# A change to a kernel

A Trainium2 kernel in raw Bass. Each change is traced through the code before it is run; then its result is given, and at the end why.

## The inputs

From the reference program:

~~~python
kernel_name = 'mk_flamingo_gated_d2_seqx_r4_308b7f'
~~~

The reference program's inputs, by name, type and shape:

~~~text
x: float32 [4, 512, 512]
ctx_1024: float32 [4, 512, 256]
fside_BxSx2_0: float32 [4, 512, 2]
g_xattn: float32 [2]
g_ffn: float32 [2]
L0_xattn_in_proj_w: float32 [512, 256]
L0_xattn_conv_w: float32 [512, 1, 4]
L0_xattn_conv_b: float32 [512]
L0_xattn_x_proj_w: float32 [48, 512]
L0_xattn_dt_proj_w: float32 [512, 16]
L0_xattn_dt_proj_b: float32 [512]
L0_xattn_A_log: float32 [512, 16]
L0_xattn_D: float32 [512]
L0_ffn_gate_w: float32 [512, 16]
L0_ffn_expert_bias: float32 [16]
L0_ffn_shared_gate_w: float32 [512, 256]
L0_ffn_shared_up_w: float32 [512, 256]
L0_ffn_shared_down_w: float32 [256, 512]
L0_ffn_experts_gate_up: float32 [16, 512, 512]
L0_ffn_experts_down: float32 [16, 256, 512]
L1_xattn_Wq: float32 [512, 512]
L1_xattn_Wkv: float32 [256, 1024]
L1_xattn_Wout: float32 [512, 512]
L1_xattn_bout: float32 [512]
L1_ffn_w1: float32 [2048, 512]
L1_ffn_w2: float32 [512, 2048]
~~~

## The kernel

This version passes the check below. Parts that the changes do not touch are left out, as marked.

~~~python
from contextlib import ExitStack
import numpy as np
import concourse.bass as bass
from concourse import mybir
F32 = mybir.dt.float32
BF16 = mybir.dt.bfloat16
I32 = mybir.dt.int32
U32 = mybir.dt.uint32
U8 = mybir.dt.uint8
ALU = mybir.AluOpType
ACT = mybir.ActivationFunctionType
AX = mybir.AxisListType
P = 128
B, L, D = 4, 512, 512
DC = 256
T = B * L
NT = T // P
# ... lines 18 to 27 left out
def mamba(nc, x_sb, ident, tg, a, bc_dram):
    JOBS = 2 * E4
    STEPS = NS // 4
    with ExitStack() as ctx:
# ... lines 32 to 65 left out
        py = [ctx.enter_context(nc.psum_tensor(f"m_y{i}", [P, L], F32)) for i in range(E4)]
# ... lines 67 to 111 left out
        def _(sp):
# ... lines 113 to 128 left out
            for b in range(B):
# ... lines 130 to 136 left out
                def load_chunk(b, k, i, first):
# ... lines 138 to 141 left out
                    for m in range(2):
                        src = bc_dram[b, m * NS:(m + 1) * NS].rearrange("(s k) l -> s k l", k=2)[
                            bass.ds(i * 2 + k, 1)].partition_broadcast(P) if False else \
                            bc_dram[b:b + 1, bass.ds(i * 4 + m * NS + k * 2, 2), :].rearrange(
                                "o k l -> o (k l)").partition_broadcast(P)
                        sp.dma_start(bch[:, k, m].rearrange("p s l -> p (s l)"), src).then_inc(s_bc[k], 16)
                if b == 0:
                    load_chunk(b, 0, 0, True)
                    load_chunk(b, 1, 0, True)
                    with sp.Fori(1, STEPS) as i:
                        for k in range(2):
                            load_chunk(b, k, i, False)
                else:
                    with sp.Fori(0, STEPS) as i:
# ... lines 156 to 158 left out
        def _(pool):
# ... lines 160 to 173 left out
            def step(b, i):
                for k in range(2):
                    pool.wait_ge(s_bc[k], (i + b * STEPS) * 32 + 32)
                    for et in range(E4):
                        n = (i + b * STEPS) * JOBS + k * E4 + et
                        if not (b == 0 and isinstance(i, int) and i == 0 and k == 0 and et < 2):
                            pool.wait_ge(s_scan, n - 1)
                        pool.tensor_tensor(dBu[:, et % 2], bch[:, k, 0],
                                           dtu[:, b % 2, et].unsqueeze(1).broadcast_to([P, 2, L]),
                                           ALU.mult).then_inc(s_dbu, 1)
            prep_a(0)
            prep_b(0)
            for b in range(B):
                if b == 0:
                    pool.wait_ge(s_dtu, 1)
                    step(b, 0)
                    with pool.Fori(1, 2) as i:
                        step(b, i)
                else:
                    pool.wait_ge(s_dtu, b + 1)
                    with pool.Fori(0, 2) as i:
# ... lines 195 to 197 left out
                with pool.Fori(2, STEPS) as i:
# ... lines 199 to 202 left out
        def _(act):
# ... lines 204 to 246 left out
            def step(b, i):
                for k in range(2):
                    for et in range(E4):
                        n = (i + b * STEPS) * JOBS + k * E4 + et
                        if not (b == 0 and isinstance(i, int) and i == 0 and k == 0 and et < 2):
                            act.wait_ge(s_scan, n - 1)
                        for m in range(2):
                            last = act.activation(dA[:, et % 2, m, 1:L], dt[:, b % 2, et, 1:L], ACT.Exp,
                                                  scale=negA[:, bass.ds(i * 4 + (et * NS + k * 2 + m), 1)])
                        last.then_inc(s_dA, 1)
# ... lines 257 to 260 left out
            for b in range(B):
                act.wait_ge(s_dt, b + 1)
                if b == 0:
                    step(b, 0)
                    with act.Fori(1, 2) as i:
                        step(b, i)
                else:
                    with act.Fori(0, 2) as i:
# ... lines 269 to 271 left out
                with act.Fori(2, STEPS) as i:
# ... lines 273 to 276 left out
        def _(dve):
# ... lines 278 to 339 left out
            def step(b, i):
                jobs = [(k, et) for k in range(2) for et in range(E4)]
                scan(b, i, *jobs[0])
                for m in range(1, JOBS):
                    scan(b, i, *jobs[m])
                    terms(b, i, *jobs[m - 1])
                terms(b, i, *jobs[-1])
# ... lines 347 to 362 left out
            for b in range(B):
                if b == 0:
                    step(b, 0)
                    with dve.Fori(1, 2) as i:
                        step(b, i)
                else:
                    with dve.Fori(0, 2) as i:
# ... lines 370 to 372 left out
                with dve.Fori(2, STEPS) as i:
# ... lines 374 to 378 left out
        def _(pe):
# ... lines 380 to 412 left out
            def step(b, i):
                for k in range(2):
                    for et in range(E4):
                        n = (i + b * STEPS) * JOBS + k * E4 + et
                        pe.wait_ge(s_hc, n + 1)
                        for m in range(2):
                            last = pe.matmul(py[et][:], ident[:], hc[:, et % 2, m], start=False, stop=True,
                                             skip_group_check=True)
                        last.then_inc(s_y, 1)
# ... lines 422 to 424 left out
            for b in range(B):
# ... lines 426 to 430 left out
                with pe.Fori(0, 2) as i:
# ... lines 432 to 434 left out
                with pe.Fori(2, STEPS) as i:
# ... lines 436 to 445 left out
NE = 16
F = 256
KF = F // P
ST = 2 * NT + NE - 1
RING = 4
def moe(nc, x_sb, ident, tg, a, xg_dram, yg_dram, s_zero):
    with ExitStack() as ctx:
# ... lines 453 to 462 left out
        w_gate = sb("w_gate", [P, KD, NE])
        bias = sb("bias", [P, NE])
# ... lines 465 to 468 left out
        ws2 = sb("ws2", [P, KF, D])
        w1 = sb("w1", [P, RING, KD, 2 * F])
        w2 = sb("w2", [P, RING, KF, D])
# ... lines 472 to 477 left out
        score = sb("score", [P, NT, NE])
        biased = sb("biased", [P, NT, NE])
# ... lines 480 to 482 left out
        onehot = sb("onehot", [P, 2, NT, NE])
        member = sb("member", [P, NT, NE], BF16)
        tot = sb("tot", [P, NT, NE])
        cum = sb("cum", [P, NT + 1, NE])
        cnt = sb("cnt", [P, 4, NE])
        cnti = sb("cnti", [P, 2, NE], I32)
        pos = sb("pos", [P, NT, NE])
        prod = sb("prod", [P, 4, NT, NE])
# ... lines 491 to 495 left out
        over = sb("over", [P, ST + 1, NE])
        ejf = sb("ejf", [P, ST + 1])
        ej = sb("ej", [P, 2, ST + 1], I32)
        ends = sb("ends", [P, NE], I32)
# ... lines 500 to 504 left out
        prt = ctx.enter_context(nc.psum_tensor("e_rt", [P, 2, NT, NE], F32))
# ... lines 506 to 517 left out
        s_ej = sem("tile_experts")
# ... lines 519 to 527 left out
        s_wl = [sem(f"expert_loaded{i}") for i in range(RING)]
# ... lines 529 to 534 left out
        def _(sp):
# ... lines 536 to 539 left out
            sp.dma_start(ws1[:, :, 0:F], a["sh_gate"].rearrange("(k p) e -> p k e", p=P)).then_inc(s_w, 16)
            sp.dma_start(ws1[:, :, F:2 * F], a["sh_up"].rearrange("(k p) e -> p k e", p=P)).then_inc(s_w, 16)
            sp.dma_start(ws2[:], a["sh_down"].rearrange("(k p) e -> p k e", p=P)).then_inc(s_w, 16)
            def load_expert(e, r):
                sp.dma_start(w1[:, r], a["ex_gu"][bass.ds(e, 1)].rearrange("o (k p) f -> p (o k) f", p=P))\
                    .then_inc(s_wl[r], 16)
                sp.dma_start(w2[:, r], a["ex_dn"][bass.ds(e, 1)].rearrange("o (k p) f -> p (o k) f", p=P))\
                    .then_inc(s_wl[r], 16)
            def ready(r, turn):
                sp.wait_ge(s_wl[r], turn * 32)
                sp.sem_inc(s_wr, 1)
            for r in range(RING):
                load_expert(r, r)
            for r in range(RING):
                ready(r, 1)
            sp.wait_ge(s_ej, 2)
            with sp.Fori(1, NE // RING) as i:
                for r in range(RING):
                    sp.wait_ge(s_y, sp.value_load(ends[0:1, bass.ds(i * RING + (r - RING), 1)], min_val=NT,
                                                  max_val=NT + ST))
                    load_expert(i * RING + r, r)
                    if r >= 1:
                        ready(r - 1, i + 1)
                ready(RING - 1, i + 1)
        @block.gpsimd
        def _(pool):
            pool.wait_ge(s_slot, 1)
            pool.wait_ge(s_zero, 16)
            for k in range(2):
                for t in range(NT):
                    pool.indirect_dma_start(xg_dram.rearrange("j p d -> (j p) d"),
                                            bass.IndirectOffsetOnAxis(ap=slot[:, k, t:t + 1], axis=0),
                                            xn[:, t, :], None).then_inc(s_sct, 16)
            def store(j, par):
                pool.wait_ge(s_yc, j + 1 + NT)
                pool.dma_start(yg_dram[bass.ds(j, 1)].rearrange("o p d -> (o p) d"), yo[:, par])\
                    .then_inc(s_yst[par], 16)
            with pool.Fori(0, ST // 2) as i:
                for par in range(2):
                    store(i * 2 + par, par)
            store(ST - 1, 0)
            pool.wait_ge(s_yst[0], 16 * (ST - ST // 2))
            pool.wait_ge(s_yst[1], 16 * (ST // 2))
            for t in range(NT):
                if t >= 2:
                    pool.wait_ge(s_cmb, 2 * (t - 1))
                for k in range(2):
                    pool.indirect_dma_start(yk[:, t % 2, k, :], None, yg_dram.rearrange("j p d -> (j p) d"),
                                            bass.IndirectOffsetOnAxis(ap=slot[:, k, t:t + 1], axis=0))\
                        .then_inc(s_gat[t % 2], 16)
        def silu_step(act, n, par):
            act.wait_ge(s_gu, n + 1)
            act.activation(sg[:, par], pgu[par][:, 0:F], ACT.Silu).then_inc(s_sg, 1)
        @block.scalar
        def _(act):
            act.wait_ge(s_ln, LN_VAR)
            act.activation(rstd[:], rstd[:], ACT.Sqrt).then_inc(s_sd, 1)
            act.wait_ge(s_ln, LN_READY)
            for t in range(NT):
                act.activation(xn[:, t], x_sb[:, t], ACT.Identity, scale=rstd[:, t:t + 1], bias=nmr[:, t:t + 1])\
                    .then_inc(s_xn, 1)
            act.wait_ge(s_lg, 1)
            act.activation(score[:], prt[:, 0], ACT.Sigmoid).then_inc(s_sc, 1)
            for t in range(NT):
                if t >= 2:
                    act.wait_ge(s_hm, t - 1)
                silu_step(act, t, t % 2)
            def load(j, par):
                act.dma_start(xg[:, par], xg_dram[bass.ds(j, 1)].rearrange("o p d -> (o p) d"))\
                    .then_inc(s_ld[par], 16)
            def tile(j, par, more=True):
                act.wait_ge(s_xt, NT + 1 + j)
                act.wait_ge(s_gu, NT + j - 1)
                act.activation(xgT[:, par], pxt[par][:], ACT.Copy).then_inc(s_xtc, 1)
                if more:
                    load(j + 2, par)
            def silu(j, par):
                act.wait_ge(s_hm, NT + j - 1)
                silu_step(act, NT + j, par)
            act.wait_ge(s_sct, 16 * 2 * NT)
# ... lines 620 to 636 stand in the diff
            for t in range(NT):
                dve.bn_stats(stats[:, t], x_sb[:, t]).then_inc(s_ln, 1)
            dve.wait_ge(s_ln, NT)
            for t in range(NT):
                dve.bn_aggr(mv[:, t], stats[:, t]).then_inc(s_ln, 1)
            dve.wait_ge(s_ln, 2 * NT)
            dve.tensor_scalar(rstd[:], mv[:, :, 1], EPS, None, ALU.add).then_inc(s_ln, 1)
            dve.wait_ge(s_sd, 1)
            dve.reciprocal(rstd[:], rstd[:]).then_inc(s_ln, 1)
            dve.wait_ge(s_ln, LN_RSTD)
            dve.scalar_tensor_tensor(nmr[:], mv[:, :, 0], -1.0, rstd[:], ALU.mult, ALU.mult).then_inc(s_ln, 1)
            dve.wait_ge(s_w, 16 * 7)
            dve.tensor_copy(tri[:, 0], lower[:]).then_inc(s_tri, 1)
            dve.memset(tri[:, 1], 1.0).then_inc(s_tri, 1)
            for t in range(NT):
                dve.wait_ge(s_xt, t + 1)
                dve.tensor_copy(xnT[:, :, t * P:(t + 1) * P], pxt[t % 2][:]).then_inc(s_xtc, 1)
            step = [0]
            def done(ins):
                step[0] += 1
                ins.then_inc(s_r, 1)
                dve.wait_ge(s_r, step[0])
            dve.wait_ge(s_sc, 1)
            done(dve.tensor_tensor(biased[:], score[:], bias[:].unsqueeze(1).broadcast_to([P, NT, NE]), ALU.add))
            for t in range(NT):
                last = dve.max(top8[:, t], biased[:, t])
            done(last)
            for t in range(NT):
                last = dve.max_index(idx8[:, t], top8[:, t], biased[:, t])
            done(last)
            done(dve.tensor_copy(idxf[:], idx8[:, :, 0:2]))
            for k in range(2):
                last = dve.tensor_tensor(onehot[:, k], iota[:, 0:NE].unsqueeze(1).broadcast_to([P, NT, NE]),
                                         idxf[:, :, k:k + 1].broadcast_to([P, NT, NE]), ALU.is_equal)
            done(last)
            done(dve.tensor_tensor(member[:], onehot[:, 0], onehot[:, 1], ALU.add))
            dve.wait_ge(s_cnt, 1)
            dve.memset(cum[:, 0], 0.0)
            done(dve.tensor_copy(tot[:], prt[:, 1]))
            for t in range(NT):
                done(dve.tensor_tensor(cum[:, t + 1], cum[:, t], tot[:, t], ALU.add))
            done(dve.tensor_scalar(cnti[:, 0], cum[:, NT], float(P - 1), None, ALU.add))
            done(dve.tensor_scalar(cnti[:, 1], cnti[:, 0], 7, None, ALU.logical_shift_right))
            done(dve.tensor_copy(cnt[:, 0], cnti[:, 1]))
            done(dve.memset(cnt[:, 3], 1.0))
            done(dve.tensor_tensor_scan(cnt[:, 1], cnt[:, 3], cnt[:, 0], 0.0, ALU.mult, ALU.add))
            done(dve.tensor_tensor(cnt[:, 2], cnt[:, 1], cnt[:, 0], ALU.subtract))
            done(dve.tensor_scalar(cnt[:, 2], cnt[:, 2], float(P), None, ALU.mult))
            done(dve.tensor_tensor(over[:], iota[:, 0:ST + 1].unsqueeze(2).broadcast_to([P, ST + 1, NE]),
                                   cnt[:, 1].unsqueeze(1).broadcast_to([P, ST + 1, NE]), ALU.is_ge))
            done(dve.tensor_reduce(ejf[:], over[:], AX.X, ALU.add))
            done(dve.tensor_scalar(ej[:, 0], ejf[:], float(NE - 1), None, ALU.min))
            dve.tensor_scalar(ej[:, 1], ej[:, 0], RING - 1, None, ALU.bitwise_and).then_inc(s_ej, 1)
            dve.tensor_scalar(ends[:], cnt[:, 1], float(NT), None, ALU.add).then_inc(s_ej, 1)
            done(dve.tensor_tensor(pos[:], prt[:, 0], cum[:, 0:NT], ALU.add))
            done(dve.tensor_tensor(pos[:], pos[:], cnt[:, 2].unsqueeze(1).broadcast_to([P, NT, NE]), ALU.add))
            for k in range(2):
                dve.tensor_tensor(prod[:, k], onehot[:, k], pos[:], ALU.mult)
                last = dve.tensor_tensor(prod[:, 2 + k], onehot[:, k], score[:], ALU.mult)
            done(last)
            for k in range(2):
                dve.tensor_reduce(slotf[:, k], prod[:, k], AX.X, ALU.add)
                last = dve.tensor_reduce(sk[:, k], prod[:, 2 + k], AX.X, ALU.add)
            done(last)
            dve.tensor_copy(slot[:], slotf[:]).then_inc(s_slot, 1)
            done(dve.tensor_tensor(den[:], sk[:, 0], sk[:, 1], ALU.add))
            done(dve.tensor_scalar(den[:], den[:], 1e-20, None, ALU.add))
            done(dve.reciprocal(den[:], den[:]))
            for k in range(2):
                last = dve.scalar_tensor_tensor(wk[:, k], sk[:, k], tg[:, 0:1], den[:], ALU.mult, ALU.mult)
            done(last)
            def hidden(n, par):
                dve.wait_ge(s_sg, n + 1)
                if not (isinstance(n, int) and n < 2):
                    dve.wait_ge(s_ht, n - 1)
                dve.tensor_tensor(hm[:, par], sg[:, par], pgu[par][:, F:2 * F], ALU.mult).then_inc(s_hm, 1)
            def hidden_copy(n, par):
                dve.wait_ge(s_ht, n + 1)
                if not (isinstance(n, int) and n < 2):
                    dve.wait_ge(s_y, n - 1)
                dve.tensor_copy(hT[:, par], pht[:, 2 * par:2 * par + 2]).then_inc(s_htc, 1)
            def shared_out(t):
                dve.wait_ge(s_y, t + 1)
                dve.scalar_tensor_tensor(x_sb[:, t], pyo[t % 2][:], tg[:, 0:1], x_sb[:, t], ALU.mult, ALU.add)\
                    .then_inc(s_yc, 1)
            def routed_out(j, par):
                dve.wait_ge(s_y, NT + j + 1)
                if not (isinstance(j, int) and j < 2):
                    dve.wait_ge(s_yst[par], (j // 2 if isinstance(j, int) else j // 2) * 16)
                dve.tensor_copy(yo[:, par], pyo[par][:]).then_inc(s_yc, 1)
            hidden(0, 0)
            for t in range(1, NT):
                hidden_copy(t - 1, (t - 1) % 2)
                hidden(t, t % 2)
                shared_out(t - 1)
            hidden_copy(NT - 1, 1)
            shared_out(NT - 1)
            def step_dve(i2, m, first=False):
                j = i2 + m
                hidden_copy(NT + j - 1, (m - 1) % 2)
                hidden(NT + j, m % 2)
                dve.wait_ge(s_y, NT + j)
                if not first:
                    dve.wait_ge(s_yst[(m - 1) % 2], i2 * 8 + ((m - 1) // 2) * 16)
                dve.tensor_copy(yo[:, (m - 1) % 2], pyo[(m - 1) % 2][:]).then_inc(s_yc, 1)
            hidden(NT, 0)
            step_dve(0, 1, True)
            step_dve(0, 2, True)
            with dve.Fori(1, ST // 2) as i:
                step_dve(i * 2, 1)
                step_dve(i * 2, 2)
            hidden_copy(NT + ST - 1, 0)
            dve.wait_ge(s_y, NT + ST)
            dve.wait_ge(s_yst[0], 16 * (ST // 2))
            dve.tensor_copy(yo[:, 0], pyo[0][:]).then_inc(s_yc, 1)
            for t in range(NT):
                dve.wait_ge(s_gat[t % 2], 32 * (t // 2 + 1))
                for k in range(2):
                    if k == 1:
                        dve.wait_ge(s_cmb, 2 * t + 1)
                    dve.scalar_tensor_tensor(x_sb[:, t], yk[:, t % 2, k], wk[:, k, t:t + 1], x_sb[:, t],
                                             ALU.mult, ALU.add).then_inc(s_cmb, 1)
        def logits_tile(pe, t):
            pe.wait_ge(s_xtc, t + 1)
            for k in range(KD):
                last = pe.matmul(prt[:, 0, t], xnT[:, k, t * P:(t + 1) * P], w_gate[:, k], start=(k == 0),
                                 stop=(k == KD - 1))
            return last
        @block.tensor
        def _(pe):
            pe.wait_ge(s_w, 16 * 7)
            for t in range(NT):
                pe.wait_ge(s_xn, t + 1)
                if t >= 2:
                    pe.wait_ge(s_xtc, t - 1)
                for k in range(KD):
                    last = pe.transpose(pxt[t % 2][:, k], xn[:, t, k * P:(k + 1) * P], ident[:])
                last.then_inc(s_xt, 1)
                if t >= 1:
                    logits_tile(pe, t - 1)
            logits_tile(pe, NT - 1).then_inc(s_lg, 1)
            def up(n, lhs, rhs, par):
                if not (isinstance(n, int) and n < 2):
                    pe.wait_ge(s_hm, n - 1)
                for k in range(KD):
                    last = pe.matmul(pgu[par][:], lhs(k), rhs(k), start=(k == 0), stop=(k == KD - 1))
                last.then_inc(s_gu, 1)
            def turn(n, par):
                pe.wait_ge(s_hm, n + 1)
                if not (isinstance(n, int) and n < 2):
                    pe.wait_ge(s_htc, n)
                for k in range(KF):
                    last = pe.transpose(pht[:, 2 * par + k], hm[:, par, k * P:(k + 1) * P], ident[:])
                last.then_inc(s_ht, 1)
            def down(n, rhs, par):
                pe.wait_ge(s_htc, n + 1)
                if not (isinstance(n, int) and n < 2):
                    pe.wait_ge(s_yc, n - 1)
                for k in range(KF):
                    last = pe.matmul(pyo[par][:], hT[:, par, k], rhs(k), start=(k == 0), stop=(k == KF - 1))
                last.then_inc(s_y, 1)
            def shared_up(t):
# ... lines 799 to 817 stand in the diff
                if not (isinstance(j, int) and j < 2):
                    pe.wait_ge(s_xtc, NT + j - 1)
# ... lines 820 to 852 stand in the diff
SCALE = HD ** -0.5
TURN_HIGH = 6.28125
TURN_LOW = float(2 * np.pi - TURN_HIGH)
TWO_PI = float(2 * np.pi)
SIN_MAX = 3.1415925
MAGIC = 12582912.0
VW = HD + 1
def attention_inputs(nc, x_sb, ident, a, qk_dram, v_dram):
    ITEMS = 2 * KD
    N = B * ITEMS
    with ExitStack() as ctx:
        def sb(name, shape, dt=F32):
            return ctx.enter_context(nc.sbuf_tensor("q_" + name, shape, dt))
        def sem(name):
            return ctx.enter_context(nc.semaphore("q_" + name))
        stats = sb("stats", [P, NT, 6])
        mv = sb("mv", [P, NT, 2])
        rstd = sb("rstd", [P, NT])
        nmr = sb("nmr", [P, NT])
        xn = sb("xn", [P, 2, D])
        xnT = sb("xnT", [P, KD, T])
        ctxT = sb("ctxT", [P, KC, T])
        wq = sb("wq", [P, KD, D])
        wkv = sb("wkv", [P, KC, 2 * D])
        posT = sb("posT", [2, T])
        freq = sb("freq", [2, P])
        swap = sb("swap", [P, P])
        sign = sb("sign", [P, 1])
        ang = sb("ang", [P, 2, T])
        turns = sb("turns", [P, 2, T])
        qs = sb("qs", [P, 4, L])
        t1 = sb("t1", [P, 4, L])
        t2 = sb("t2", [P, 4, L])
        qr = sb("qr", [P, 4, L])
        r1 = sb("r1", [P, 4, L])
        parts = sb("parts", [P, 4, 3, L], BF16)
        va = sb("va", [P, 2, NH, VW])
        pxt = [ctx.enter_context(nc.psum_tensor(f"q_xt{i}", [P, KD, P], F32)) for i in range(2)]
        pq = [ctx.enter_context(nc.psum_tensor(f"q_q{i}", [P, L], F32)) for i in range(2)]
        pw = [ctx.enter_context(nc.psum_tensor(f"q_w{i}", [P, L], F32)) for i in range(2)]
        pv = [ctx.enter_context(nc.psum_tensor(f"q_v{i}", [P, NH, HD], F32)) for i in range(2)]
        s_w = sem("weights_loaded")
        s_ln = sem("ln_steps")
        s_sd = sem("ln_std")
        s_xn = sem("normalised")
        s_xt = sem("x_transposed")
        s_xtc = sem("x_transposed_copied")
        s_ang = sem("angles")
        s_ar = sem("angles_read")
        s_a = sem("angle_steps")
        s_sin = sem("sines")
        s_tab = sem("tables_ready")
        s_one = sem("ones_set")
        s_vm = sem("v_done")
        s_vc = sem("v_copied")
        s_vs = [sem(f"v_stored{i}") for i in range(2)]
        s_qm = sem("projected")
        s_qc = sem("projection_copied")
        s_sw = sem("swapped")
        s_t1 = sem("cos_term")
        s_t2 = sem("sin_term")
        s_qr = sem("rotated")
        s_p1 = sem("part1")
        s_r1 = sem("rest1")
        s_p2 = sem("part2")
        s_p3 = sem("part3")
        s_ps = [sem(f"parts_stored{i}") for i in range(4)]
        block = ctx.enter_context(nc.Block())
        def late(n, k):
            return not isinstance(n, int) or n >= k
        @block.sync
        def _(sp):
            sp.dma_start(posT[:], a["posT"]).then_inc(s_w, 16)
            sp.dma_start(freq[:], a["freq"]).then_inc(s_w, 16)
            sp.dma_start(swap[:], a["swap"]).then_inc(s_w, 16)
            sp.dma_start(sign[:], a["sign"]).then_inc(s_w, 16)
            sp.dma_start(ctxT[:], a["ctxT"].rearrange("(k p) t -> p k t", p=P)).then_inc(s_w, 16)
            sp.dma_start(wkv[:], a["wkv"].rearrange("(k p) e -> p k e", p=P)).then_inc(s_w, 16)
            sp.dma_start(wq[:], a["wq"].rearrange("(k p) e -> p k e", p=P)).then_inc(s_w, 16)
            for t in range(NT):
# ... lines 933 to 935 left out
            def store(i, m):
                n = i * ITEMS + m
                sp.wait_ge(s_p3, n + 1)
                dst = qk_dram[m % 2, :, bass.ds(i, 1), m // 2].rearrange("a o p t -> p (a o) t")
                sp.dma_start(dst, parts[:, m % 4]).then_inc(s_ps[m % 4], 16)
            with sp.Fori(0, B) as i:
# ... lines 942 to 947 left out
        def run(eng, steps, lag):
            for m in range(ITEMS):
                steps(0, m)
            with eng.Fori(1, B) as i:
# ... lines 952 to 1019 left out
        def _(dve):
# ... lines 1021 to 1052 left out
            def steps(i, m):
                if it := at(i, m, 0):
# ... lines 1055 to 1058 left out
                    dve.tensor_tensor(t1[:, m % 4], qs[:, m % 4], ang[:, 0, bass.ds(i * L, L)], ALU.mult)\
                        .then_inc(s_t1, 1)
                if it := at(i, m, 1):
                    n, r = it[0] * ITEMS + it[1], it[1] % 4
                    dve.wait_ge(s_sw, n + 1)
                    dve.tensor_tensor(t2[:, r], pw[r % 2][:], ang[:, 1, bass.ds(it[0] * L, L)], ALU.mult)\
# ... lines 1065 to 1067 left out
        def _(pe):
# ... lines 1069 to 1089 left out
            def steps(i, m):
                if at(i, m, 0):
# ... lines 1092 to 1096 left out
                    for k in range(kn):
                        last = pe.matmul(pq[m % 2][:], w[:, k, ft], src[:, k, bass.ds(i * L, L)], start=(k == 0),
# ... lines 1099 to 1111 left out
def attention(nc, ident, identb, a, qk_dram, v_dram, m_dram, at_dram):
    RG = 4
    with ExitStack() as ctx:
# ... lines 1115 to 1159 left out
        def run(eng, step):
            for r in range(RG):
                step(0, r)
            with eng.Fori(1, NG // RG - 1) as i:
# ... lines 1164 to 1170 left out
        def _(sp):
            sp.dma_start(sel[:], a["sel"]).then_inc(s_sel, 16)
            def load_qk(i, r):
# ... lines 1174 to 1176 left out
                for j, (qp, kp) in enumerate(zip(Q_PART, K_PART)):
                    rows = slice(j * HD, (j + 1) * HD)
                    for m, (dst, part) in enumerate(((qs, qp), (ks, kp))):
                        src = qk_dram[m, part].rearrange("b f (h d) t -> (b f h) d t", d=HD)[bass.ds(g * G4, G4)]
                        sp.dma_start(dst[rows, r % RG], src.rearrange("h d t -> d h t")).then_inc(s_ld[r % RG], 16)
            def load_v(i, r):
# ... lines 1183 to 1185 left out
                sp.dma_start(va[:, r % RG], v_dram[bass.ds(g, 1)].rearrange("o p k c -> p (o k) c"))\
                    .then_inc(s_lv[r % RG], 16)
            def maxima(i, r):
                g = no(i, r)
                sp.wait_ge(s_mc, g + 1)
                sp.dma_start(m_dram[bass.ds(g, 1)].rearrange("o r c -> (o r) c"), mT[:, r % 2]).then_inc(s_md, 16)
                sp.wait_ge(s_md, 16 * g + 16)
                sp.dma_start(qs[KR:KM, r % RG].rearrange("a h t -> a (h t)"),
                             m_dram[bass.ds(g, 1)].rearrange("o (a r) c -> (o a) (r c)", a=3))\
                    .then_inc(s_mq[r % RG], 16)
            def step(i, r):
                if inside(i, r + 3):
                    load_qk(i, r + 3)
                if inside(i, r + 1):
                    load_v(i, r + 1)
                    if after(i, r, 1):
                        maxima(i, r + 1)
# ... lines 1203 to 1209 left out
        def _(pool):
            pool.memset(ks[KR:P, :, :, :], 1.0).then_inc(s_one, 1)
            def step(i, r):
                g, r2 = no(i, r), r % 2
                pool.wait_ge(s_r, g + 1)
                if after(i, r, 2):
                    pool.wait_ge(s_o[r2], 64 * (i * (RG // 2) + r // 2))
                pool.tensor_tensor(an[:, r2], aT[:, r2], rd[:, r2], ALU.mult).then_inc(s_a, 1)
                pool.wait_ge(s_a, g + 1)
                for j in range(G4):
                    dst = at_dram.rearrange("b (h d) t -> (b h) d t", d=HD)[bass.ds(g * G4 + j, 1)]
                    pool.dma_start(dst.rearrange("o d t -> (o d) t"), an[32 * j:32 * j + HD, r2])\
                        .then_inc(s_o[r2], 16)
# ... lines 1223 to 1247 left out
            def step(i, r):
                for h in range(G4):
                    exps(i, r, h)
                    if h == 1 and after(i, r, 1) and inside(i, r + 1):
                        copy_max(i, r + 1)
                if after(i, r, 1):
                    copy_values(i, r - 1)
# ... lines 1255 to 1288 left out
            def step(i, r):
                if inside(i, r + 2):
                    for h in range(G4):
                        maxes(i, r + 2, h)
                if after(i, r, 2):
                    recip(i, r - 2)
                if inside(i, r + 2):
                    split(i, r + 2)
# ... lines 1297 to 1304 left out
        def _(pe):
# ... lines 1306 to 1319 left out
            def turn(i, r):
                g = no(i, r)
                pe.wait_ge(s_n, g * 4 + 4)
                if after(i, r, 1):
                    pe.wait_ge(s_mc, g)
                if after(i, r, 4):
                    pe.wait_ge(s_r, g - 3)
                pe.transpose(pmt, m3[:, r % 2].rearrange("p a c -> p (a c)"), identb[:]).then_inc(s_mt, 1)
# ... lines 1328 to 1356 left out
            def step(i, r):
                for h in range(G4):
                    if inside(i, r + 2):
                        scores(i, r + 2, h)
                    by_key(i, r, h)
                    if after(i, r, 1):
                        values(i, r - 1, h)
                    if h == 1 and after(i, r, 1) and inside(i, r + 1):
                        turn(i, r + 1)
                    if h == 2 and after(i, r, 2):
                        denominators(i, r - 2)
            for g in range(2):
                for h in range(G4):
                    scores(0, g, h)
                turn(0, g)
# ... lines 1372 to 1379 left out
def attention_out_and_ffn(nc, x_sb, ident, identb, tg, a, at_dram, out):
    with ExitStack() as ctx:
# ... lines 1382 to 1451 left out
        def run(eng, step, lag):
# ... lines 1453 to 1455 left out
            with eng.Fori(lag // 2 + 1, NT // 2) as i:
# ... lines 1457 to 1464 left out
        def _(sp):
# ... lines 1466 to 1474 left out
            with sp.Fori(0, NT) as t:
                sp.wait_ge(s_x, t + 1)
                sp.dma_start(out.rearrange("(t p) d -> t p d", p=P)[bass.ds(t, 1)].rearrange("o p d -> (o p) d"),
                             x_sb[:, bass.ds(t, 1), :].rearrange("p o d -> p (o d)")).then_inc(s_o, 16)
# ... lines 1479 to 1515 left out
            def step(i, r):
                if has(i):
                    t = i * 2 + r
                    for c in range(2):
                        act.wait_ge(s_c1, t + 1)
                        act.wait_ge(s_up, t * 2 + (c + 1))
                        if c == 0 and has(i, 1):
                            act.wait_ge(s_hq, t - 1)
                        act.activation(h[:, r, c * 2 * L:(c + 1) * 2 * L], pup[c][:].rearrange("p a l -> p (a l)"),
                                       ACT.Gelu, scale=c1r[:, r:r + 1]).then_inc(s_h, 1)
                if has(i, 1):
                    t = i * 2 + (r - 2)
                    act.wait_ge(s_ht, t + 1)
                    if has(i, 2):
                        act.wait_ge(s_dn, t - 1)
                    act.activation(hqT[:, r], pht[:], ACT.Copy).then_inc(s_htc, 1)
                if has(i):
                    t = i * 2 + r
                    act.wait_ge(s_a2, t * 5 + 4)
                    act.activation(h[:, r], h[:, r], ACT.Identity, scale=sc2[:, r], bias=magic[:, 0:1]).then_inc(s_v, 1)
            run(act, step, 2)
        @block.vector
        def _(dve):
# ... lines 1539 to 1590 left out
            def step(i, r):
                if has(i):
                    t = i * 2 + r
                    dve.wait_ge(s_h, t * 2 + 2)
                    if not isinstance(i, int) or i + 1 < NT // 2:
                        dve.tensor_tensor(c1r[:, r:r + 1], am[:, bass.ds(t + 2, 1)], back[:, 0:1], ALU.mult)\
                            .then_inc(s_c1, 1)
                    if has(i, 1):
                        dve.wait_ge(s_v, t - 1)
                    dve.tensor_reduce(am2[:, r], h[:, r], AX.X, ALU.max, apply_absolute_value=True).then_inc(s_a2, 1)
                    dve.wait_ge(s_a2, t * 5 + 1)
                    dve.tensor_scalar(am2[:, r], am2[:, r], EPS, None, ALU.max).then_inc(s_a2, 1)
                    dve.wait_ge(s_a2, t * 5 + 2)
                    dve.reciprocal(sc2[:, r], am2[:, r]).then_inc(s_a2, 1)
                    dve.wait_ge(s_a2, t * 5 + 3)
                    dve.tensor_scalar(sc2[:, r], sc2[:, r], QMAX, None, ALU.mult).then_inc(s_a2, 1)
                if has(i, 1):
                    t = i * 2 + (r - 2)
                    dve.wait_ge(s_dn, t + 1)
                    xt = x_sb[:, bass.ds(t, 1), :].rearrange("p o d -> p (o d)")
                    dve.scalar_tensor_tensor(xt, pdn[r][:], c2[:, r], xt, ALU.mult, ALU.add).then_inc(s_x, 1)
                if has(i):
                    t = i * 2 + r
                    if has(i, 1):
                        dve.wait_ge(s_x, t - 1)
                    dve.tensor_scalar(c2[:, r], am2[:, r], back[:, 1:2], None, ALU.mult).then_inc(s_a2, 1)
                    dve.wait_ge(s_v, t + 1)
                    dve.tensor_scalar(h[:, r], h[:, r], MAGIC + QMAX, MAGIC + QMIN, ALU.min, ALU.max).then_inc(s_cl, 1)
                    dve.wait_ge(s_cl, t + 1)
                    if has(i, 1):
                        dve.wait_ge(s_ht, t - 1)
                    dve.tensor_scalar(hq[:, r], h[:, r], MAGIC, None, ALU.subtract).then_inc(s_hq, 1)
            run(dve, step, 2)
        @block.tensor
        def _(pe):
# ... lines 1626 to 1648 left out
            def step(i, r):
                if has(i):
                    t = i * 2 + r
                    for c in range(2):
                        if has(i, 1) or r == 1:
                            pe.wait_ge(s_h, t * 2 + (c - 1))
                        for q in range(2):
                            f = (2 * c + q) * L
                            for k in range(KD):
                                last = pe.matmul(pup[c][:, q], xqT[:, k, bass.ds(t * P, P)], w1q[:, k, f:f + L],
                                                 start=(k == 0), stop=(k == KD - 1))
                        last.then_inc(s_up, 1)
                if has(i, 1):
                    t = i * 2 + (r - 2)
                    pe.wait_ge(s_hq, t + 1)
                    if has(i, 2) or r == 1:
                        pe.wait_ge(s_htc, t)
                    for k in range(KH):
                        last = pe.transpose(pht[:, k], hq[:, r, k * P:(k + 1) * P], identb[:])
                    last.then_inc(s_ht, 1)
                    pe.wait_ge(s_htc, t + 1)
                    if has(i, 2):
                        pe.wait_ge(s_x, t - 1)
                    for k in range(KH):
                        last = pe.matmul(pdn[r][:], hqT[:, r, k], w2q[:, k], start=(k == 0), stop=(k == KH - 1))
                    last.then_inc(s_dn, 1)
            run(pe, step, 2)
def build(nc, a, out):
# ... lines 1677 to 1679 left out
    xg_dram = dram("xg_dram", (ST, P, D))
    yg_dram = dram("yg_dram", (ST, P, D))
# ... lines 1682 to 1685 left out
    with ExitStack() as ctx:
# ... lines 1687 to 1694 left out
        with nc.Block() as block:
            @block.gpsimd
            def _(pool):
                pool.memset(zeros[:], 0.0).then_inc(s_z, 1)
                pool.wait_ge(s_z, 1)
                pool.dma_start(xg_dram.rearrange("j p d -> p j d"),
                               zeros[:].unsqueeze(1).broadcast_to([P, ST, D])).then_inc(s_zero, 16)
# ... lines 1702 to 1785 left out
~~~

## The check

Each version is built for the chip and then run in the instruction-level simulator with its race detector on. The run must end, and the outputs must be finite and agree with the reference within bounds. A version can fail by a data race, a semaphore race, a deadlock, NaN or inf, wrong values, a read of memory that it has not written, or a refusal by the build. The simulator fills memory that was never written with NaN and refuses most reads of bytes that still belong to an earlier tile.

## Change 1, to the kernel above

~~~diff
--- before.py
+++ after.py
@@ -620,17 +620,15 @@
             load(0, 0)
             load(1, 1)
             tile(0, 0)
+            silu(0, 0)
             tile(1, 1)
-            silu(0, 0)
             with act.Fori(0, (ST - 5) // 2) as i:
                 for m in range(2):
+                    silu(i * 2 + (m + 1), (m + 1) % 2)
                     tile(i * 2 + (m + 2), m)
-                    silu(i * 2 + (m + 1), (m + 1) % 2)
-            tile(ST - 3, 0)
-            silu(ST - 4, 1)
-            for j in (ST - 2, ST - 1):
-                tile(j, j % 2, more=False)
+            for j in range(ST - 3, ST):
                 silu(j - 1, (j - 1) % 2)
+                tile(j, j % 2, more=(j < ST - 2))
             silu(ST - 1, 0)
         @block.vector
         def _(dve):
@@ -799,19 +797,16 @@
                 up(t, lambda k: xnT[:, k, t * P:(t + 1) * P], lambda k: ws1[:, k], t % 2)
             pe.wait_ge(s_tri, 2)
             shared_up(0)
-            shared_up(1)
+            turn(0, 0)
             pe.wait_ge(s_r, 6)
             pe.matmul(prt[:, 0].rearrange("p t e -> p (t e)"), tri[:, 0], member[:].rearrange("p t e -> p (t e)"),
                       start=True, stop=True)
             pe.matmul(prt[:, 1].rearrange("p t e -> p (t e)"), tri[:, 1], member[:].rearrange("p t e -> p (t e)"),
                       start=True, stop=True, skip_group_check=True).then_inc(s_cnt, 1)
-            turn(0, 0)
-            down(0, lambda k: ws2[:, k], 0)
-            for t in range(2, NT):
-                turn(t - 1, (t - 1) % 2)
+            for t in range(1, NT):
                 shared_up(t)
                 down(t - 1, lambda k: ws2[:, k], (t - 1) % 2)
-            turn(NT - 1, 1)
+                turn(t, t % 2)
             down(NT - 1, lambda k: ws2[:, k], 1)
             def fetch(j, par, nload):
                 pe.wait_ge(s_ld[par], nload)
@@ -820,33 +815,35 @@
                 for k in range(KD):
                     last = pe.transpose(pxt[par][:, k], xg[:, par, k * P:(k + 1) * P], ident[:])
                 last.then_inc(s_xt, 1)
-            def routed_up(j, par):
-                e = pe.value_load(ej[0:1, 0, bass.ds(j, 1)], min_val=0, max_val=NE - 1)
-                r = pe.value_load(ej[0:1, 1, bass.ds(j, 1)], min_val=0, max_val=RING - 1)
+            def routed_up(j, par, e, r):
                 pe.wait_ge(s_wr, e + 1)
                 pe.wait_ge(s_xtc, NT + j + 1)
                 up(NT + j, lambda k: xgT[:, par, k], lambda k: w1[:, bass.ds(r, 1), k].rearrange("p o f -> p (o f)"), par)
-            def routed_down(j, par):
-                r = pe.value_load(ej[0:1, 1, bass.ds(j, 1)], min_val=0, max_val=RING - 1)
+            def routed_down(j, par, r):
                 down(NT + j, lambda k: w2[:, bass.ds(r, 1), k].rearrange("p o f -> p (o f)"), par)
-            def step(i, m):
-                turn(NT + i * 2 + (m - 1), (m - 1) % 2)
-                routed_up(i * 2 + m, m % 2)
-                routed_down(i * 2 + (m - 1), (m - 1) % 2)
-                fetch(i * 2 + (m + 1), (m + 1) % 2, (i + (m + 1) // 2) * 16 + 16)
+            def expert(j):
+                return pe.value_load(ej[0:1, 0, bass.ds(j, 1)], min_val=0, max_val=NE - 1)
+            def place(j):
+                return pe.value_load(ej[0:1, 1, bass.ds(j, 1)], min_val=0, max_val=RING - 1)
+            def step(i, m, last=False):
+                j = i * 2 + m
+                e, r, before = expert(j), place(j), place(i * 2 + (m - 1))
+                routed_up(j, m % 2, e, r)
+                if not last:
+                    fetch(i * 2 + (m + 1), (m + 1) % 2, (i + (m + 1) // 2) * 16 + 16)
+                routed_down(i * 2 + (m - 1), (m - 1) % 2, before)
+                turn(NT + j, m % 2)
             fetch(0, 0, 16)
+            pe.wait_ge(s_ej, 2)
+            routed_up(0, 0, expert(0), place(0))
             fetch(1, 1, 16)
-            pe.wait_ge(s_ej, 2)
-            routed_up(0, 0)
-            with pe.Fori(0, (ST - 3) // 2) as i:
+            turn(NT, 0)
+            with pe.Fori(0, (ST - 1) // 2 - 1) as i:
                 step(i, 1)
                 step(i, 2)
-            step((ST - 3) // 2, 1)
-            turn(NT + ST - 2, 1)
-            routed_up(ST - 1, 0)
-            routed_down(ST - 2, 1)
-            turn(NT + ST - 1, 0)
-            routed_down(ST - 1, 0)
+            step((ST - 1) // 2 - 1, 1)
+            step((ST - 1) // 2 - 1, 2, last=True)
+            routed_down(ST - 1, 0, place(ST - 1))
 NH, HD = 32, 16
 G4 = 4
 NG = B * NH // G4
~~~

### Trace

1. The diff in order, with NT = 16, NE = 16, ST = 2·16+15 = 47.
 - Scalar engine: `silu(0, 0)` moves before `tile(1, 1)`; each loop pair becomes silu then tile; the tail is a loop over j = 44, 45, 46. Touches `xgT`, `sg`, `xg`, and s_xtc, s_sg, s_ld.
 - Tensor engine, shared part: `shared_up(1)` is replaced by `turn(0, 0)`, ahead of `pe.wait_ge(s_r, 6)` and the two `prt` matmuls that increment s_cnt. The loop becomes up(t), down(t-1), turn(t). Touches `pgu`, `pht`, `pyo`, s_gu, s_ht, s_y, s_hm.
 - Tensor engine, routed part: the register loads move into `expert` and `place`; the step becomes up, fetch, down, turn; the bound of the loop is written differently but stays 22, and the tail changes. Touches `ej`, `w1`, `w2`, `pxt`, `pgu`, `pht`, `pyo`.

2. Scalar indices. The loop runs (47-5)//2 = 21 trips.
 - i = 0: silu 1, tile 2, silu 2, tile 3.
 - i = 10: silu 21, tile 22, silu 22, tile 23.
 - i = 20: silu 41, tile 42, silu 42, tile 43.
 - Tail: silu 43, tile 44; silu 44, tile 45; silu 45, tile 46; then silu 46.

 Does every tile load its successor? `more=(j < ST - 2)` is true only for 44, so tile 44 loads 46 and tiles 45 and 46 load nothing. Loads 0 to 46 are each issued once, so the counts match.

3. Are the scalar buffers still guarded in the new order? `tile(j)` waits `act.wait_ge(s_gu, NT + j - 1)`, which is the completion of up(NT+j-2), the last reader of `xgT[:, par]`. It also waits s_xt at NT+1+j before reading `pxt[par]` and before reloading `xg[:, par]`. `silu` waits s_hm at NT+j-1, which means that hidden number NT+j-2 has finished with `sg[:, par]`. The waits sit inside the functions, so they moved with the calls. These buffers are covered.

4. Shared part of the tensor queue. It runs `pe.wait_ge(s_tri, 2)`, then `shared_up(0)`, which passes `up` without an s_hm wait because n = 0 and increments s_gu to 1. Then comes `turn(0, 0)`, whose first line is `pe.wait_ge(s_hm, n + 1)`, a wait for s_hm ≥ 1. Only after it do `pe.wait_ge(s_r, 6)` and the matmuls ending in `.then_inc(s_cnt, 1)` stand.

 The question: what raises s_hm, and can it do so before s_cnt has risen? The one increment of s_hm is in the vector function `hidden`: `dve.tensor_tensor(hm[:, par], sg[:, par], ...).then_inc(s_hm, 1)`. The first call is `hidden(0, 0)`, directly before the vector loop `for t in range(1, NT)`.

5. The vector program up to that call, in order:
 - LayerNorm statistics and `tri`.
 - Sixteen copies of `pxt` into `xnT`.
 - `dve.wait_ge(s_sc, 1)`.
 - The six done() steps: `biased` (s_r = 1), `top8` (2), `idx8` (3), `idxf` (4), `onehot` (5), `member` (6).
 - `dve.wait_ge(s_cnt, 1)`.
 - The copy of `prt[:, 1]` into `tot`, the cumulative sums, `ej`, `slot` and `wk`.
 - Then the definitions, and `hidden(0, 0)`.

 So `hidden(0, 0)` is behind `dve.wait_ge(s_cnt, 1)` on the vector queue. The Trainium skill states that VectorE's queue is strict FIFO, so nothing behind the wait can overtake it.

6. Values when the queues stop:
 - Vector: s_r has reached 6; it waits for s_cnt ≥ 1, and s_cnt is 0.
 - Tensor: s_gu is 1; it waits for s_hm ≥ 1, and s_hm is 0. Its increment of s_cnt stands after that wait, and the page on TensorE gives only LDWEIGHTS pulled ahead of matmuls, never a matmul moved over its semaphore wait.
 - Scalar: `silu_step(act, 0, 0)` runs at s_gu = 1 and raises s_sg to 1; t = 1 then waits for s_gu ≥ 2, which never comes.
 - GpSimd waits for s_slot, which stands later on the vector queue.

 Could another engine meet either wait? s_cnt has its one increment on the second `prt` matmul, and s_hm its one increment in `hidden`. Neither has another incrementer among the printed instructions.

 In the old order `shared_up(0)` and `shared_up(1)` need no s_hm, the `prt` matmuls follow, and `turn(0, 0)` comes after s_cnt. There the vector engine could go on and reach `hidden(0, 0)`. The move turns the two queues into a cycle: tensor waits on vector's s_hm, vector waits on tensor's s_cnt.

7. The rest of the shared loop, for completeness. At t = 1: up(1), down(0), turn(1). down(0) needs s_htc = 1, which is `hidden_copy(0)`, behind s_ht = 1 from turn(0). At t = 2, up(2) waits for s_hm ≥ 1. At t = 15, turn(15) waits for s_hm ≥ 16, and vector's hidden(15) follows hidden_copy(14). These close on their own, but none is reached.

8. Routed part. `expert` and `place` read `ej` with `pe.value_load`; `pe.wait_ge(s_ej, 2)` stands ahead of the first, `routed_up(0, 0, expert(0), place(0))`. The loop has (47-1)//2 - 1 = 22 trips.
 - i = 0: j = 1, 2.
 - i = 11: j = 23, 24.
 - i = 21: j = 43, 44.
 - Tail: step(22, 1) is j = 45 and fetches 46 with count (22+1)·16+16 = 384, which is 24 even loads. step(22, 2, last=True) is j = 46 without a fetch. Then down for 46.

 Does the last fetch match? Even tiles 0 to 46 are 24 loads, 24·16 = 384, so it does. up(NT+j) waits for s_hm ≥ NT+j-1, so hidden number NT+j-2 has read `pgu[par]`; turn(NT+j) comes after down(NT+j-1). The counts hold here too.

9. Weighing. The scalar reorder and the routed indices close by their counts. The shared part holds a cycle that depends on no timing: both waits precede both increments in program order. No access before the stop is newly unordered, and the new helpers take the same operands as the old code, so nothing in the build is seen to refuse. The forecast is that the run stops with the tensor engine at s_hm ≥ 1 inside `turn(0, 0)` and the vector engine at s_cnt ≥ 1.

Verdict before the run: it deadlocks (chance of passing: 2 in 100).

### Result

The version deadlocked.

~~~text
DeadlockException: Deadlock detected!
simulate(): machine quiescent with 53 timeline(s) still parked — deadlock:
  core 0 I-3769: parked on SemWait { wait: SyncWait { sync_type: semaphore, id: 154, ant_name: Some("e_tile_experts"), wait_mode: sem_ge_imm, wait_value: Some(2), wait_reg: None }, receive_overhead_ns: 0 }
  core 0 I-3902: parked on SemWait { wait: SyncWait { sync_type: semaphore, id: 153, ant_name: Some("e_slots_ready"), wait_mode: sem_ge_imm, wait_value: Some(1), wait_reg: None }, receive_overhead_ns: 8 }
  core 0 I-4166: parked on SemWait { wait: SyncWait { sync_type: semaphore, id: 156, ant_name: Some("e_up_done"), wait_mode: sem_ge_imm, wait_value: Some(2), wait_reg: None }, receive_overhead_ns: 8 }
  core 0 I-4411: parked on SemWait { wait: SyncWait { sync_type: semaphore, id: 152, ant_name: Some("e_counted"), wait_mode: sem_ge_imm, wait_value: Some(1), wait_reg: None }, receive_overhead_ns: 7 }
[cut]
~~~

## Trying a fix

Steps 4 to 6 found this. Vector is parked on "e_counted" at 1, scalar on "e_up_done" at 2, GpSimd on "e_slots_ready" at 1; the tensor line is cut. The `prt` matmuls must be queued before `turn(0, 0)`.

~~~diff
--- before.py
+++ after.py
@@ -798,5 +798,4 @@
             pe.wait_ge(s_tri, 2)
             shared_up(0)
-            turn(0, 0)
             pe.wait_ge(s_r, 6)
             pe.matmul(prt[:, 0].rearrange("p t e -> p (t e)"), tri[:, 0], member[:].rearrange("p t e -> p (t e)"),
@@ -804,4 +803,5 @@
             pe.matmul(prt[:, 1].rearrange("p t e -> p (t e)"), tri[:, 1], member[:].rearrange("p t e -> p (t e)"),
                       start=True, stop=True, skip_group_check=True).then_inc(s_cnt, 1)
+            turn(0, 0)
             for t in range(1, NT):
                 shared_up(t)
~~~

The matmuls wait only for s_r ≥ 6, so s_cnt rises, vector reaches `hidden(0, 0)`, and `turn(0, 0)` gets s_hm = 1. The new loop then runs up(t), down(t-1), turn(t), whose waits on s_htc, s_yc and s_hm are each met earlier on the vector queue. Buffer guards travel with the functions. The remaining risk is the routed order, which the deadlock hid; recounted, it closes up to tile 46. Chance of passing: 92 in 100.

The patched version passed the check.

The pass confirms that the cycle is gone and that the routed order closes up to tile 46 in the simulator; the patched version was not run on a chip. The patch cures the fault and keeps the rest of change 1. It takes back only the place of `turn(0, 0)` ahead of the s_r wait; `shared_up(1)` stays behind that wait, where change 1 had put it. "must be queued before" is too strong: moving `hidden(0, 0)` ahead of `dve.wait_ge(s_cnt, 1)` would also break the cycle.

## Why change 1 failed

A wait can be met only by increments that do not themselves depend on that wait, whether through program order on one queue or through waits on other queues. Here the tensor queue's s_hm wait stood before its s_cnt increment, and the vector queue's s_cnt wait stood before its s_hm increment. For the chip the argument rests on the Trainium skill: VectorE's queue is strict FIFO and matmuls start in program order, so a chip would hang on the failing version too (not run). Before the change, the shared ups issued first needed no s_hm, and `turn(0, 0)` came only after the s_cnt increment.

The trace in hindsight. The forecast of the trace was right. Steps 4 to 6 decided it, and they hold; the result confirms step 6's scalar and GpSimd waits. Step 3's two claims, that the s_hm wait frees `sg[:, par]` and that the s_gu wait frees `xgT[:, par]`, agree with the code, as do 21 scalar trips, 22 tensor trips and 24·16 = 384. The patched version keeps the scalar and routed reorder, so its pass in the simulator bears out steps 2, 3 and 8 there. It also keeps the shared loop that step 7 traced.

To carry over. When a call that begins with a wait is moved ahead of another instruction on the same queue, find the instruction that meets the wait and check whether that instruction depends, through its own queue or a chain of waits over other queues, on something the moved call now stands in front of.
